# A change to a kernel

A Trainium2 kernel in raw Bass. Each change is traced through the code before it is run; then its result is given, and at the end why.

## The inputs

From the reference program:

~~~python
kernel_name = 'mk_flamingo_gated_d2_seqx_r8_46d15c'
~~~

The reference program's inputs, by name, type and shape:

~~~text
x: float32 [2, 256, 128]
ctx_1024: float32 [2, 512, 128]
mask_1x1xSxS2_bk0: bool [1, 1, 256, 512]
mask_BxSxS2_bk1: bool [2, 256, 512]
g_xattn: float32 [2]
g_ffn: float32 [2]
L0_xattn_Wq: float32 [128, 128]
L0_xattn_bq: float32 [128]
L0_xattn_Wk: float32 [128, 128]
L0_xattn_bk: float32 [128]
L0_xattn_Wv: float32 [128, 128]
L0_xattn_bv: float32 [128]
L0_xattn_Wo: float32 [128, 128]
L0_xattn_bo: float32 [128]
L0_ffn_weight: float32 [128, 128]
L1_xattn_W_Q: float32 [1024, 128]
L1_xattn_b_Q: float32 [1024]
L1_xattn_W_K: float32 [1024, 128]
L1_xattn_b_K: float32 [1024]
L1_xattn_W_V: float32 [1024, 128]
L1_xattn_b_V: float32 [1024]
L1_xattn_W_out: float32 [128, 1024]
L1_xattn_b_out: float32 [128]
L1_ffn_Wg: float32 [128, 32]
L1_ffn_W1: float32 [32, 128, 64]
L1_ffn_W2: float32 [32, 64, 128]
L1_ffn_W3: float32 [32, 128, 64]
L1_ffn_Ws1: float32 [128, 128]
L1_ffn_Ws2: float32 [128, 128]
L1_ffn_Ws3: float32 [128, 128]
~~~

## The kernel

This version passes the check below. Parts that the changes do not touch are left out, as marked.

~~~python
import concourse.bass as bass
from concourse import mybir
from contextlib import ExitStack
F32 = mybir.dt.float32
F32R = mybir.dt.float32r
BF16 = mybir.dt.bfloat16
U8 = mybir.dt.uint8
ALU = mybir.AluOpType
ACT = mybir.ActivationFunctionType
X = mybir.AxisListType.X
P = 128
B, SQ, SK = 2, 256, 512
TOK = B * SQ
NT = TOK // P
NC = B * SK // P
NQ = SQ // P
NK = SK // P
LN_EPS = 1e-5
COL, NCOLS = {}, 0
for _name, _n in (("bq0", 4), ("bk0", 4), ("bq1", 8), ("bk1", 8), ("gates", 4), ("lo_k", 1), ("lo_q", 1),
                  ("head_row", 4), ("neg_half", 4), ("bv0", 4), ("bv1", 8)):
    COL[_name], NCOLS = slice(NCOLS, NCOLS + _n), NCOLS + _n
FAR = 1.7e38
EXPERTS, HID, TOP = 32, 64, 4
CAP = 4 * TOK * TOP // EXPERTS
PAIRS = EXPERTS // 2
HALVES = PAIRS + 1
LEAD = 6
NS, NP, NCOL = 3, 6, 8
NV = 4
class Block:
    def __init__(self, m, layer, b, g, first):
        self.m, self.layer, self.b, self.g, self.first = m, layer, b, g, first
        self.heads, self.width, self.depth = ((4, 32, 8), (2, 64, 64))[layer]
        self.groups = (4, 8)[layer]
        self.units = self.heads * NQ
        self.end = first + self.units
        last = layer == 1 and b == B - 1 and g == self.groups - 1
        self.mix_at = self.end + (1 if last else (2, 3)[layer])
        self.copy_at = self.mix_at + (2 if layer == 1 and not last else 1)
        self.out_at = self.copy_at + 1
def make_blocks():
    blocks, first = [], 0
    for layer in range(2):
        for b in range(B):
            for g in range((4, 8)[layer]):
                blocks.append(Block(len(blocks), layer, b, g, first))
                first = blocks[-1].end
    return blocks
BLOCKS = make_blocks()
TOTAL = BLOCKS[-1].end
EXPERTS_AT = TOTAL + 2
LN01_AT = 6
Y_DONE = {(k.layer, k.b): k.out_at + 1 for k in BLOCKS if k.g == k.groups - 1}
def make_plan():
    before = [("k", 0), ("ln", 0, 0), ("q", 0), ("v", 0)]
    plan = {}
    ahead = ({"k": 13, "q": 11, "v": 10}, {"k": 11, "q": 9, "v": 4})
    for k in BLOCKS[1:]:
        for name, slots in ahead[k.layer].items():
            plan.setdefault(k.first - slots, []).append((name, k.m))
    plan.setdefault(4, []).append(("turn_fw",))
    plan.setdefault(LN01_AT + 5, []).append(("ln", 0, 1))
    for b in range(B):
        for o, job in ((4, ("ln", 1, b)), (7, ("rotate", b)), (11, ("turn_xq", b)), (13, ("ffn", b)),
                       (17, ("ln", 2, b))):
            plan.setdefault(Y_DONE[0, b] + o, []).append(job)
    after = {}
    for o, name in ((4, "ln"), (6, "logits"), (11, "rank"), (13, "turn_gate")):
        for b in range(B):
            job = (name, 3, b) if name == "ln" else (name, b)
            (after if b else plan).setdefault(Y_DONE[1, b] + o, []).append(job)
    order = before + [j for t in sorted(plan) for j in plan[t]] + [j for o in sorted(after) for j in after[o]]
    number = {j: n for n, j in enumerate(order)}
    last = [j for o in after for j in after[o]]
    place, count = {}, [0, 0]
    for j in order:
        i = 1 if j in last else number[j] % 2
        place[j] = (i, count[i])
        count[i] += 1
    highs, count = {}, 0
    for j in order:
        if j[0] in ("k", "q"):
            count += 1
            highs[j] = count
    return before, plan, after, number, place, highs
BEFORE, PLAN, AFTER, NUMBER, PLACE, HIGHS = make_plan()
MORE_ON_ACT = (36, 46, 48, 68, 70, 78, 80, 102, 110, 112)
SPREAD_STEP = 8
SPREAD_AT = [BLOCKS[12].first + 1 + 4 * i for i in range(EXPERTS // SPREAD_STEP)]
def on_act(u):
    return u % 2 == 1 or u in MORE_ON_ACT
def unit(u):
    k = [k for k in BLOCKS if k.first <= u < k.end][0]
    return (k, *divmod(u - k.first, NQ))
def build(nc, a, out):
    ctx = ExitStack()
    with ctx:
        def sb(name, shape, dt=F32):
            return ctx.enter_context(nc.sbuf_tensor(name, shape, dt))
        def sem(name):
            return ctx.enter_context(nc.semaphore(name))
        bank = [ctx.enter_context(nc.psum_tensor(f"bank{i}", [P, 512], F32)) for i in range(8)]
        score_bank = bank[0:2]
        turn_bank = bank[2:4]
        mix_bank, y_bank = bank[4], bank[7]
        job_banks = bank[5:7]
        u_bank, v_bank, g_bank, moe_bank = bank[0:2], bank[2:4], bank[5], (bank[4], bank[7])
        ident = sb("ident", [P, P])
        had = sb("had", [P, P])
        cols = sb("cols", [P, NCOLS])
        lo_k, lo_q = cols[:, COL["lo_k"]], cols[:, COL["lo_q"]]
        head_row, gates = cols[:, COL["head_row"]], cols[:, COL["gates"]]
        bq0, bk0, bv0, bq1, bk1, bv1 = (cols[:, COL[n]] for n in ("bq0", "bk0", "bv0", "bq1", "bk1", "bv1"))
        neg_half = cols[:, COL["neg_half"]]
        tanh_g = sb("tanh_g", [P, 4])
# ... lines 117 to 125 left out
        tmp = sb("tmp", [P, NQ, P])
        masked = sb("masked", [P, NS, SK])
        probs = sb("probs", [P, NP, SK])
        neg_max = sb("neg_max", [P, NCOL])
        sums = sb("sums", [P, NCOL])
        rsum = sb("rsum", [P, NCOL])
        probsT = sb("probsT", [P, 2, 4, NK, SQ])
        mixT = sb("mixT", [P, 2, SQ])
        val = sb("val", [P, NV, NK, P])
        high_k = sb("high_k", [P, SK], F32R)
        high_q = sb("high_q", [P, SQ], F32R)
        stack_f = sb("stack_f", [P, SQ])
        w0T = sb("w0T", [P, 4, 4, P])
        minus_bq0 = sb("minus_bq0", [P, 4])
        minus_bk0 = sb("minus_bk0", [P, 4])
        bo0 = sb("bo0", [P, P])
        m0_u8 = sb("m0_u8", [P, NQ, SK], U8)
        mask0 = sb("mask0", [P, NQ, SK], BF16)
        k0 = sb("k0", [P, 2, SK], F32R)
        q0 = sb("q0", [P, 2, 4, SQ], F32R)
        w1T = sb("w1T", [P, 8, 4, P])
        bo1 = sb("bo1", [P, P])
        m1_u8 = sb("m1_u8", [P, B, NQ, SK], U8)
        mask1 = sb("mask1", [P, B, NQ, SK], BF16)
        k1_high = sb("k1_high", [P, 2, SK], F32R)
        k1_low = sb("k1_low", [P, 2, SK], F32R)
        q1_split = sb("q1_split", [P, 2, 2, SQ], F32R)
        k1_both = sb("k1_both", [P, 2, 2, SK], F32R)
        q1 = sb("q1", [P, 2, 2, 2, SQ], F32R)
        q1_high, q1_both = q1[:, :, :, 0, :], q1[:, :, :, 1, :]
        fw = sb("fw", [P, P])
        fq = sb("fq", [P, P])
        fs = sb("fs", [P, 2, P])
        fcol = sb("fcol", [P, 4])
        fwT = sb("fwT", [P, P])
        xh = sb("xh", [P, NQ, P])
        xq = sb("xq", [P, NQ, P])
        xqT = sb("xqT", [P, SQ])
        qs = sb("qs", [P, 3, NQ])
        wg = sb("wg", [P, EXPERTS])
        we1 = sb("we1", [P, HALVES, P])
        we3 = sb("we3", [P, HALVES, P])
        we2 = sb("we2", [P, HALVES, P])
        lg = sb("lg", [P, NQ])
        ls = sb("ls", [P, NQ])
        lr = sb("lr", [P, NQ])
        ex = sb("ex", [P, NQ, EXPERTS])
        sc = sb("sc", [P, NQ, EXPERTS])
        top8 = sb("top8", [P, NQ, 8])
        above = sb("above", [P, NQ, EXPERTS])
        equal = sb("equal", [P, NQ, EXPERTS])
        run = sb("run", [P, NQ, EXPERTS])
# ... lines 178 to 194 left out
        warm_ready = sem("warm_ready")
        mask_ready = [sem("mask0_ready"), sem("mask1_ready")]
        tanh_ready = sem("tanh_ready")
        fw_ready = sem("fw_ready")
        dve_step = sem("dve_step")
        var_ready = sem("var_ready")
        rstd_ready = sem("rstd_ready")
        minus_ready = sem("minus_ready")
        xn_ready = sem("xn_ready")
        scored = sem("scored")
        maxed = sem("maxed")
        exped = sem("exped")
        recipped = sem("recipped")
        normed = sem("normed")
        turned = sem("turned")
        copied = [sem("copied0"), sem("copied1")]
        mixed = sem("mixed")
        mix_copied = sem("mix_copied")
        projected_out = sem("projected_out")
        job_done = sem("job_done")
        job_free = [sem("job_free0"), sem("job_free1")]
        half_done = sem("half_done")
        high_ready = sem("high_ready")
        k_stacked = [sem("k_stacked0"), sem("k_stacked1")]
        q_stacked = [sem("q_stacked0"), sem("q_stacked1")]
        q0_ready = sem("q0_ready")
        y_used = sem("y_used")
        xq_ready = sem("xq_ready")
        lmax_ready = sem("lmax_ready")
        sel_ready = sem("sel_ready")
        spread_ready = sem("spread_ready")
        wgt_ready = sem("wgt_ready")
        gate_copied = sem("gate_copied")
        gateT_ready = sem("gateT_ready")
        u_ready = sem("u_ready")
        v_ready = sem("v_ready")
        g_ready = sem("g_ready")
        silu_ready = sem("silu_ready")
        prod_ready = sem("prod_ready")
        hid_ready = sem("hid_ready")
        down_done = sem("down_done")
        stored = sem("stored")
        LN = {(0, 0): 0, (0, 1): 1, (1, 0): 2, (2, 0): 3, (1, 1): 4, (2, 1): 5, (3, 0): 6, (3, 1): 7}
        def ln_tiles(n, b):
            return range(NQ * b, NQ * b + NQ)
        def xn_count(n, b):
            return NQ * (LN[n, b] + 1)
        def freed(job):
            return job_free[PLACE[job][0]], PLACE[job][1] + 1
        block = ctx.enter_context(nc.Block())
        @block.sync
        def _(sp):
            sp.dma_start(x_sb[:, 0:NQ, :], a["x"][:, 0:NQ, :]).then_inc(ld["x0"], 16)
            sp.dma_start(ctxT[:, 0:SK], a["ctxT"][:, 0:SK]).then_inc(ld["ctx0"], 16)
            sp.dma_start(m0_u8[:, :, :], a["mask0"]).then_inc(ld["m0"], 16)
            sp.dma_start(bo0[:, :], a["L0_xattn_bo"].partition_broadcast(P)).then_inc(ld["bo0"], 16)
            sp.dma_start(w0T[:, 1:4, :, :], a["w0T"][:, 1:4, :, :]).then_inc(ld["w0"], 16)
            sp.dma_start(fw[:, :], a["L0_ffn_weight"]).then_inc(ld["fw"], 16)
            sp.dma_start(x_sb[:, NQ:NT, :], a["x"][:, NQ:NT, :]).then_inc(ld["x1"], 16)
            sp.dma_start(ctxT[:, SK:2 * SK], a["ctxT"][:, SK:2 * SK]).then_inc(ld["ctx1"], 16)
            sp.dma_start(had[:, :], a["hadamard"]).then_inc(ld["had"], 16)
            sp.dma_start(m1_u8[:, :, :, :], a["mask1"]).then_inc(ld["m1"], 16)
            sp.dma_start(w1T[:, :, :, :], a["w1T"]).then_inc(ld["w1"], 16)
            sp.dma_start(bo1[:, :], a["L1_xattn_b_out"].partition_broadcast(P)).then_inc(ld["bo1"], 16)
            sp.dma_start(wg[:, :], a["L1_ffn_Wg"]).then_inc(ld["moe"], 16)
            for w, name in ((we1, "we1"), (we3, "we3"), (we2, "we2")):
                sp.dma_start(w[:, :, :], a[name]).then_inc(ld["moe"], 16)
            own = [slice(64 * h, 64 * h + 64) for h in range(2)]
            def stack_k(k):
                i = k.m % 2
                sp.wait_ge(*freed(("k", k.m)))
                sp.wait_ge(scored, BLOCKS[k.m - 2].end)
                for h in range(2):
                    sp.dma_start(k1_both[own[h], i, h, :].bitcast(F32), k1_low[own[h], i, :].bitcast(F32)).then_inc(k_stacked[i], 16)
                    sp.dma_start(k1_both[own[1 - h], i, h, :].bitcast(F32), k1_high[own[h], i, :].bitcast(F32)).then_inc(k_stacked[i], 16)
            def stack_q(k):
                i = k.m % 2
                sp.wait_ge(*freed(("q", k.m)))
                sp.wait_ge(scored, BLOCKS[k.m - 2].end)
                for h in range(2):
                    for copy in range(2):
                        sp.dma_start(q1[own[h], i, h, copy, :].bitcast(F32),
                                     q1_split[own[h], i, 0, :].bitcast(F32)).then_inc(q_stacked[i], 16)
                    sp.dma_start(q1_both[own[1 - h], i, h, :].bitcast(F32),
                                 q1_split[own[h], i, 1, :].bitcast(F32)).then_inc(q_stacked[i], 16)
            for t in sorted(PLAN):
                for j in PLAN[t]:
                    if j[0] in ("k", "q") and BLOCKS[j[1]].layer == 1:
                        (stack_k if j[0] == "k" else stack_q)(BLOCKS[j[1]])
            for b in range(B):
                sp.wait_ge(y_used, 5 + b)
                sp.dma_start(out.rearrange("b (t p) d -> p b t d", p=P)[:, b, :, :],
                             x_sb[:, NQ * b:NQ * b + NQ, :]).then_inc(stored, 16)
            sp.wait_ge(stored, 16 * B)
        @block.gpsimd
        def _(pool):
            late = [0]
            def publish_late(ins):
                late[0] += 1
                ins.then_inc(late_ready, 1)
                pool.wait_ge(late_ready, late[0])
            def rstd_of(n, b):
                pool.wait_ge(var_ready, LN[n, b] + 1)
                ts = ln_tiles(n, b)
                cols = slice(ts[0], ts[-1] + 1)
                pool.tensor_tensor(rstd[:, cols], veps[:, cols], neg_half[:, cols], ALU.pow).then_inc(rstd_ready, 1)
            def norm(u):
                pool.wait_ge(recipped, u + 1)
                p = probs[:, u % NP, :]
                pool.tensor_scalar(p, p, rsum[:, u % NCOL:u % NCOL + 1], 1.0, ALU.mult, ALU.mult).then_inc(normed, 1)
            def q_stack(m):
                pool.wait_ge(*freed(("q", m)))
                if m >= 2:
                    pool.wait_ge(scored, BLOCKS[m - 2].end)
                for j in range(4):
                    pool.tensor_scalar(q0[:, m % 2, j, :], stack_f[:, :], head_row[:, j:j + 1], 1.0,
                                       ALU.mult, ALU.mult).then_inc(q0_ready, 1)
            pool.memset(warm[:, :], 0.0).then_inc(warm_ready, 1)
            publish_late(pool.memset(val[:, :, :, :], 0.0))
            publish_late(pool.memset(q1_high[64:P, :, 0, :].bitcast(F32), 0.0))
            publish_late(pool.memset(q1_high[0:64, :, 1, :].bitcast(F32), 0.0))
            pool.wait_ge(ld["cols"], 16)
            rstd_of(0, 0)
# ... lines 318 to 320 left out
            for t in range(-LEAD, TOTAL):
                if 0 <= t + LEAD - 3 < TOTAL:
                    norm(t + LEAD - 3)
                for job in PLAN.get(t - 1, ()):
                    if job[0] == "q" and BLOCKS[job[1]].layer == 0:
                        q_stack(job[1])
                if t == LN01_AT + 1:
# ... lines 328 to 333 left out
                if t == Y_DONE[1, 0] + 2:
                    rstd_of(3, 0)
                if t >= 12 and t % 2 == 0 and t < 12 + 2 * B * NQ:
                    pool.wait_ge(ld["m1"], 16)
                    b, i = divmod((t - 12) // 2, NQ)
# ... lines 339 to 349 left out
        def _(act):
# ... lines 351 to 353 left out
            def exp(u):
                act.wait_ge(maxed, u + 1)
                if u >= NP:
                    act.wait_ge(turned, u - NP + 1)
                if u >= NCOL:
                    act.wait_ge(recipped, u - NCOL + 1)
                c = u % NCOL
                act.activation(probs[:, u % NP, :], masked[:, u % NS, :], ACT.Exp, scale=-1.0,
                               bias=neg_max[:, c:c + 1], accum_out=sums[:, c:c + 1]).then_inc(exped, 1)
            def copy_turned(u):
                k, h, qt = unit(u)
                act.wait_ge(turned, u + 1)
                if k.m >= 2:
                    act.wait_ge(mixed, k.m - 1)
                act.activation(probsT[:, k.m % 2, h, :, qt * P:qt * P + P],
                               turn_bank[u % 2][:, :].rearrange("p (k q) -> p k q", q=P),
                               ACT.Copy).then_inc(copied[u % 2], 1)
            def mix_copy(k):
                act.wait_ge(mixed, k.m + 1)
                if k.m >= 2:
                    act.wait_ge(projected_out, k.m - 1)
                act.activation(mixT[:, k.m % 2, :], mix_bank[:, 0:SQ], ACT.Identity,
                               bias=(bv0, bv1)[k.layer][:, k.g:k.g + 1]).then_inc(mix_copied, 1)
            def job(j):
                name, n = j[0], NUMBER[j]
                if name in ("v", "ffn", "rank"):
                    return
                job_bank, free = job_banks[PLACE[j][0]], job_free[PLACE[j][0]]
                act.wait_ge(job_done, n + 1)
                if name in ("k", "q"):
                    k = BLOCKS[j[1]]
                    cols = SK if name == "k" else SQ
                    i, row = k.m % 2, slice(k.g, k.g + 1)
                    if k.layer == 0:
                        high, sign, bias = ((high_q, lo_q, minus_bq0), (high_k, lo_k, minus_bk0))[name == "k"]
                        if k.m == 0:
                            act.wait_ge(minus_ready, 2)
                        else:
                            act.wait_ge(*freed((name, k.m - 1)))
                        act.activation(high[:, :], job_bank[:, 0:cols], ACT.Identity, bias=bias[:, row],
                                       scale=sign[:, 0:1]).then_inc(high_ready, 1)
                        return
                    bias = (bq1, bk1)[name == "k"]
                    act.wait_ge(scored, BLOCKS[k.m - 2].end)
                    high = k1_high[:, i, :] if name == "k" else q1_split[:, i, 0, :]
                    act.activation(high, job_bank[:, 0:cols], ACT.Identity, bias=bias[:, row]).then_inc(high_ready, 1)
                elif name == "ln":
                    ts = ln_tiles(*j[1:])
                    act.activation(xnT[:, j[1] % 3, ts[0] * P:(ts[-1] + 1) * P], job_bank[:, 0:len(ts) * P],
                                   ACT.Copy).then_inc(free, 1)
                elif name == "rotate":
                    act.activation(xh[:, :, :].rearrange("p t c -> p (t c)"), job_bank[:, 0:SQ], ACT.Copy).then_inc(free, 1)
                elif name == "turn_fw":
                    act.activation(fwT[:, :], job_bank[:, 0:P], ACT.Copy).then_inc(free, 1)
                elif name == "turn_xq":
                    act.activation(xqT[:, :], job_bank[:, 0:SQ], ACT.Copy).then_inc(free, 1)
                elif name == "logits":
                    act.wait_ge(lmax_ready, j[1] + 1)
                    for t in range(NQ):
                        ins = act.activation(ex[:, t, :], job_bank[:, t * EXPERTS:(t + 1) * EXPERTS], ACT.Exp,
                                             bias=lg[:, t:t + 1], accum_out=ls[:, t:t + 1])
                        ins.then_inc(*((free, 1) if t == NQ - 1 else (half_done, 1)))
                elif name == "turn_gate":
                    act.activation(gate_full[:, :], job_bank[0:2 * EXPERTS, 0:SQ], ACT.Copy).then_inc(gate_copied, 1)
                    act.activation(gate_hi[:, :], job_bank[0:2 * EXPERTS, 0:SQ], ACT.Copy).then_inc(free, 1)
            act.wait_ge(warm_ready, 1)
            act.activation(warm[:, :], warm[:, :], ACT.Exp)
            act.wait_ge(ld["cols"], 16)
# ... lines 422 to 424 left out
            def attend(t):
                for k in BLOCKS:
                    if t == k.copy_at:
                        mix_copy(k)
                for j in PLAN.get(t - 1, ()):
                    job(j)
                if 0 <= t + LEAD - 2 < TOTAL:
                    exp(t + LEAD - 2)
                if 0 <= t - 1 < TOTAL and on_act(t - 1):
                    copy_turned(t - 1)
            for t in range(-LEAD, EXPERTS_AT):
# ... lines 436 to 456 left out
        def _(dve):
            steps = [0]
            def step(ins):
                steps[0] += 1
                ins.then_inc(dve_step, 1)
                dve.wait_ge(dve_step, steps[0])
            def steps_of(instructions):
                for ins in instructions:
                    steps[0] += 1
                    ins.then_inc(dve_step, 1)
                dve.wait_ge(dve_step, steps[0])
            def ln_stats(n, b):
                ts = ln_tiles(n, b)
                steps_of([dve.bn_stats(stats[:, t, :], x_sb[:, t, :]) for t in ts])
                steps_of([dve.bn_aggr(mv[:, t, :], stats[:, t, :]) for t in ts])
                cols = slice(ts[0], ts[-1] + 1)
                dve.tensor_scalar(veps[:, cols], mv[:, cols, 1], LN_EPS, None, ALU.add).then_inc(var_ready, 1)
            def ln_norm(n, b):
                dve.wait_ge(rstd_ready, LN[n, b] + 1)
                for t in ln_tiles(n, b):
                    dve.tensor_scalar(xn[:, t, :], x_sb[:, t, :], mv[:, t, 0:1], rstd[:, t:t + 1],
                                      ALU.subtract, ALU.mult).then_inc(xn_ready, 1)
            def add_y(layer, b, bias, gate):
                x = x_sb[:, NQ * b:NQ * b + NQ, :]
                y = (moe_bank[b][:, 0:SQ] if layer == 2 else y_bank[:, b * SQ:b * SQ + SQ]).rearrange("p (t c) -> p t c", c=P)
                if bias is not None:
                    step(dve.tensor_tensor(tmp[:, :, :], y, bias[:, :].unsqueeze(1).to_broadcast([P, NQ, P]), ALU.add))
                    y = tmp[:, :, :]
                dve.scalar_tensor_tensor(out=x, in0=y, scalar=tanh_g[:, gate:gate + 1], in1=x,
                                         op0=ALU.mult, op1=ALU.add).then_inc(y_used, 1)
                dve.wait_ge(y_used, 2 * layer + b + 1)
            def mask_max(u):
                k, h, qt = unit(u)
                dve.wait_ge(scored, u + 1)
                if u >= NS:
                    dve.wait_ge(exped, u - NS + 1)
                mask = mask0[:, qt, :] if k.layer == 0 else mask1[:, k.b, qt, :]
                c = u % NCOL
                dve.tensor_tensor_reduce(out=masked[:, u % NS, :], in0=score_bank[u % 2][:, :], in1=mask,
                                         scale=-float(k.depth) ** -0.5, scalar=3.0e38, op0=ALU.add, op1=ALU.min,
                                         accum_out=neg_max[:, c:c + 1]).then_inc(maxed, 1)
            def recip(u):
                c = u % NCOL
                dve.wait_ge(exped, u + 1)
                if u >= NCOL:
                    dve.wait_ge(normed, u - NCOL + 1)
                dve.reciprocal(rsum[:, c:c + 1], sums[:, c:c + 1]).then_inc(recipped, 1)
            def copy_turned(u):
                k, h, qt = unit(u)
                dve.wait_ge(turned, u + 1)
                if k.m >= 2:
                    dve.wait_ge(mixed, k.m - 1)
                dve.tensor_copy(probsT[:, k.m % 2, h, :, qt * P:qt * P + P],
                                turn_bank[u % 2][:, :].rearrange("p (k q) -> p k q", q=P)).then_inc(copied[u % 2], 1)
            def job(j):
                name, n = j[0], NUMBER[j]
                job_bank, free = job_banks[PLACE[j][0]], job_free[PLACE[j][0]]
                if name == "v":
                    k = BLOCKS[j[1]]
                    dve.wait_ge(job_done, n + 1)
                    if k.m >= NV:
                        dve.wait_ge(mixed, k.m - NV + 1)
                    if k.layer == 0:
                        dst = val[:, k.m % NV, :, :].rearrange("p k (j c) -> p k j c", c=32)[:, :, :, 0:8]
                        src = job_bank[:, :].rearrange("p (k j c) -> p k j c", j=4, c=32)[:, :, :, 0:8]
                    else:
                        dst = val[:, k.m % NV, :, :]
                        src = job_bank[:, :].rearrange("p (k c) -> p k c", c=P)
                    dve.tensor_copy(dst, src).then_inc(free, 1)
                elif name in ("k", "q"):
                    k = BLOCKS[j[1]]
                    i, row = k.m % 2, slice(k.g, k.g + 1)
                    if k.layer == 0:
                        if name == "k":
                            if k.m >= 2:
                                dve.wait_ge(scored, BLOCKS[k.m - 2].end)
                            dst, high, bias = k0[:, i, :], high_k, bk0
                        else:
                            if k.m >= 1:
                                dve.wait_ge(q0_ready, 4 * k.m)
                            dst, high, bias = stack_f[:, :], high_q, bq0
                        cols = SK if name == "k" else SQ
                        dve.wait_ge(high_ready, HIGHS[j])
                        dve.scalar_tensor_tensor(out=dst, in0=job_bank[:, 0:cols], scalar=bias[:, row],
                                                 in1=high[:, :].bitcast(F32), op0=ALU.add, op1=ALU.add).then_inc(free, 1)
                        return
                    dve.wait_ge(scored, BLOCKS[k.m - 2].end)
                    dve.wait_ge(high_ready, HIGHS[j])
                    if name == "k":
                        low, bank_in, bias, high = k1_low[:, i, :], job_bank[:, :], bk1, k1_high[:, i, :]
                    else:
                        low, bank_in, bias, high = q1_split[:, i, 1, :], job_bank[:, 0:SQ], bq1, q1_split[:, i, 0, :]
                    dve.scalar_tensor_tensor(out=low, in0=bank_in, scalar=bias[:, row], in1=high.bitcast(F32),
                                             op0=ALU.add, op1=ALU.subtract).then_inc(free, 1)
            def quantise(b, part):
                inv = qs[:, 2, :].unsqueeze(2).to_broadcast([P, NQ, P])
                scl = qs[:, 1, :].unsqueeze(2).to_broadcast([P, NQ, P])
                rounder = 1.5 * 2.0 ** 23
                if part == 0:
                    dve.wait_ge(*freed(("rotate", b)))
                    step(dve.tensor_reduce(qs[:, 0, :], xh[:, :, :], X, ALU.max, apply_absolute_value=True))
                    step(dve.tensor_scalar(qs[:, 1, :], qs[:, 0, :], 1e-5, 1.0 / 7.0, ALU.max, ALU.mult))
                    step(dve.reciprocal(qs[:, 2, :], qs[:, 1, :]))
                    step(dve.tensor_tensor(tmp[:, :, :], xh[:, :, :], inv, ALU.mult))
                    step(dve.tensor_scalar(tmp[:, :, :], tmp[:, :, :], rounder, -rounder, ALU.add, ALU.add))
                else:
                    step(dve.tensor_scalar(tmp[:, :, :], tmp[:, :, :], -8.0, 7.0, ALU.max, ALU.min))
                    step(dve.tensor_tensor(tmp[:, :, :], tmp[:, :, :], scl, ALU.mult))
                    step(dve.tensor_tensor(tmp[:, :, :], tmp[:, :, :], xh[:, :, :], ALU.subtract))
                    dve.tensor_tensor(xq[:, :, :], xh[:, :, :], tmp[:, :, :], ALU.add).then_inc(xq_ready, 1)
            def ternary(part):
                if part == 0:
                    dve.wait_ge(ld["fw"], 16)
                    step(dve.tensor_reduce(fcol[:, 0:1], fw[:, :], X, ALU.add, apply_absolute_value=True))
                    step(dve.tensor_scalar(fcol[:, 1:2], fcol[:, 0:1], 1.0 / P, 1e-5, ALU.mult, ALU.max))
                    step(dve.reciprocal(fcol[:, 2:3], fcol[:, 1:2]))
# ... lines 573 to 606 left out
            def router(b, o):
# ... lines 608 to 615 left out
                if o == 7 - b:
                    dve.wait_ge(job_done, NUMBER["logits", b] + 1)
                    job_bank = job_banks[PLACE["logits", b][0]]
                    logits = job_bank[:, 0:NQ * EXPERTS].rearrange("p (t e) -> p t e", e=EXPERTS)
                    dve.tensor_reduce(lg[:, :], logits, X, ALU.max, negate=True).then_inc(lmax_ready, 1)
                if o == 8:
                    dve.wait_ge(late_ready, 7)
# ... lines 623 to 655 left out
            dve.wait_ge(ld["cols"], 16)
            for dst, bias, sign in ((minus_bk0, bk0, lo_k), (minus_bq0, bq0, lo_q)):
                dve.tensor_scalar(dst[:, :], bias[:, :], sign[:, 0:1], None, ALU.mult).then_inc(minus_ready, 1)
            dve.wait_ge(ld["x0"], 16)
            ln_stats(0, 0)
# ... lines 661 to 665 left out
            for t in range(-LEAD, EXPERTS_AT):
# ... lines 667 to 672 left out
                for j in PLAN.get(t - 1, ()):
                    job(j)
                if 0 <= t - 1 < TOTAL and not on_act(t - 1):
                    copy_turned(t - 1)
                if t in (-4, -3, -2):
# ... lines 678 to 686 left out
            for b in range(B):
                for p in range(HALVES):
# ... lines 689 to 694 left out
                    if p < PAIRS:
# ... lines 696 to 698 left out
                        dve.tensor_tensor(hidT[:, i, :], g_bank[:, 0:SQ], prod[:, i, :], ALU.mult).then_inc(hid_ready, 1)
                    else:
                        dve.tensor_tensor(hidT[:, i, :], v_bank[i][:, 0:SQ], silu[:, i, :], ALU.mult).then_inc(hid_ready, 1)
                    if b == 0:
# ... lines 703 to 706 left out
        def _(pe):
            def turn_tiles(dst, tiles, rows=P):
                for t, src in enumerate(tiles):
                    ins = pe.transpose(dst[0:rows, t * P:t * P + P], src, ident[:, :])
                return ins
            def job(j):
                name, (i, before) = j[0], PLACE[j]
# ... lines 714 to 716 left out
                if name in ("k", "q", "v"):
                    k = BLOCKS[j[1]]
                    wT = (w0T, w1T)[k.layer][:, k.g, :, :]
                    if k.b == 0:
                        pe.wait_ge(ld["w1" if k.layer else "w0" if k.g else "w00"], 16)
                    if name != "q":
                        pe.wait_ge(ld[f"ctx{k.b}"], 16)
                    if name == "q":
                        pe.wait_ge(*freed(("ln", 2 * k.layer, k.b)))
                        ins = pe.matmul(job_bank[:, 0:SQ], wT[:, 0, :], xnT[:, 2 * k.layer, k.b * SQ:k.b * SQ + SQ],
                                        start=True, stop=True)
                    elif name == "k":
                        ins = pe.matmul(job_bank[:, :], wT[:, 1, :], ctxT[:, k.b * SK:k.b * SK + SK], start=True, stop=True)
                    else:
                        for i in range(NK):
                            c = (k.b * NK + i) * P
                            ins = pe.matmul(job_bank[:, i * P:i * P + P], ctxT[:, c:c + P], wT[:, 2, :], start=True, stop=True)
                elif name == "ln":
                    pe.wait_ge(xn_ready, xn_count(*j[1:]))
                    ins = turn_tiles(job_bank, [xn[:, t, :] for t in ln_tiles(*j[1:])])
                elif name == "rotate":
# ... lines 738 to 740 left out
                    for t in range(NQ):
                        c = b * SQ + t * P
                        ins = pe.matmul(job_bank[:, t * P:t * P + P], xnT[:, 1, c:c + P], had[:, :], start=True, stop=True)
                elif name == "turn_xq":
                    pe.wait_ge(xq_ready, j[1] + 1)
# ... lines 746 to 749 left out
                elif name == "ffn":
                    pe.wait_ge(*freed(("turn_fw",)))
                    pe.wait_ge(*freed(("turn_xq", j[1])))
                    for t in range(NQ):
                        ins = pe.matmul(job_bank[:, t * P:t * P + P], xqT[:, t * P:t * P + P], fwT[:, :], start=True, stop=True)
                elif name == "logits":
                    pe.wait_ge(ld["moe"], 16 * 4)
                    pe.wait_ge(*freed(("ln", 3, j[1])))
                    for t in range(NQ):
                        c = j[1] * SQ + t * P
                        ins = pe.matmul(job_bank[:, t * EXPERTS:(t + 1) * EXPERTS], xnT[:, 0, c:c + P], wg[:, :],
                                        start=True, stop=True)
                elif name == "rank":
                    pe.wait_ge(sel_ready, j[1] + 1)
                    for i in range(NQ):
                        t = j[1] * NQ + i
                        for s in range(t + 1):
                            ins = pe.matmul(job_bank[:, i * EXPERTS:(i + 1) * EXPERTS],
                                            (before_b if s == t else ones_b)[:, :], sel_b[:, s, :],
                                            start=(s == 0), stop=(s == t))
                else:
                    pe.wait_ge(wgt_ready, 2 * j[1] + 2)
                    ins = turn_tiles(job_bank, [wgt[:, t, :, :].rearrange("p a e -> p (a e)") for t in range(NQ)],
                                     rows=2 * EXPERTS)
                ins.then_inc(job_done, 1)
            def scores(u):
                k, h, qt = unit(u)
                dst = score_bank[u % 2][:, :]
                i, q = k.m % 2, slice(qt * P, qt * P + P)
                pe.wait_ge(*freed(("k", k.m)))
                if u >= 2:
                    pe.wait_ge(maxed, u - 1)
                if k.layer == 0:
                    pe.wait_ge(q0_ready, 4 * k.m + h + 1)
                    pe.matmul(dst, q0[:, i, h, q], k0[:, i, :], start=True, stop=True).then_inc(scored, 1)
                else:
                    pe.wait_ge(late_ready, 3)
                    pe.wait_ge(k_stacked[i], 64 * ((k.m - 8) // 2 + 1))
                    pe.wait_ge(q_stacked[i], 96 * ((k.m - 8) // 2 + 1))
                    pe.matmul(dst, q1_high[:, i, h, q], k1_high[:, i, :], start=True, stop=False)
                    pe.matmul(dst, q1_both[:, i, h, q], k1_both[:, i, h, :], start=False, stop=True).then_inc(scored, 1)
            def turn(u):
                pe.wait_ge(normed, u + 1)
                if u >= 2:
                    pe.wait_ge(copied[u % 2], u // 2)
                turn_tiles(turn_bank[u % 2], [probs[:, u % NP, i * P:i * P + P] for i in range(NK)]).then_inc(turned, 1)
            def mix(k):
                for i in range(2):
                    pe.wait_ge(copied[i], k.end // 2)
                pe.wait_ge(*freed(("v", k.m)))
                if k.m >= 1:
                    pe.wait_ge(mix_copied, k.m)
                w = k.width
                for i in range(NK):
                    for h in range(k.heads):
                        ins = pe.matmul(mix_bank[w * h:w * h + w, 0:SQ], val[:, k.m % NV, i, w * h:w * h + w],
                                        probsT[:, k.m % 2, h, i, :], start=(i == 0), stop=(i == NK - 1))
                ins.then_inc(mixed, 1)
            def project_out(k):
                pe.wait_ge(mix_copied, k.m + 1)
                if k.g == 0 and (k.layer or k.b):
                    pe.wait_ge(y_used, 2 * k.layer + k.b)
                for t in range(NQ):
                    c = k.b * SQ + t * P
                    ins = pe.matmul(y_bank[:, c:c + P], mixT[:, k.m % 2, t * P:t * P + P],
                                    (w0T, w1T)[k.layer][:, k.g, 3, :], start=(k.g == 0 and t == 0),
                                    stop=(k.g == k.groups - 1), skip_group_check=True)
                ins.then_inc(projected_out, 1)
            for j in BEFORE:
# ... lines 819 to 821 left out
            def attend(t):
                if 0 <= t + LEAD < TOTAL:
                    scores(t + LEAD)
                for j in PLAN.get(t, ()):
                    job(j)
                for k in BLOCKS:
                    if t == k.mix_at:
                        mix(k)
                    if t == k.out_at:
                        project_out(k)
                if 0 <= t < TOTAL:
                    turn(t)
            for t in range(-LEAD, EXPERTS_AT):
                attend(t)
            def down(n):
                b, p = divmod(n, HALVES)
                pe.wait_ge(hid_ready, n + 1)
                for t in range(NQ):
                    ins = pe.matmul(moe_bank[b][:, t * P:t * P + P], hidT[:, n % 2, t * P:t * P + P], we2[:, p, :],
                                    start=(p == 0 and t == 0), stop=(p == PAIRS), skip_group_check=True)
                ins.then_inc(down_done, 1)
            pe.wait_ge(maxed, TOTAL)
# ... lines 844 to 846 left out
            for b in range(B):
                xT = xnT[:, 0, b * SQ:b * SQ + SQ]
                for p in range(HALVES):
# ... lines 850 to 855 left out
                    if n >= 2:
                        pe.wait_ge(silu_ready, n - 1)
                    pe.matmul(u_bank[i][:, 0:SQ], we1[:, p, :], xT, start=True, stop=True).then_inc(u_ready, 1)
                    if n >= 2:
                        pe.wait_ge(hid_ready, n - 1)
                    pe.matmul(v_bank[i][:, 0:SQ], we3[:, p, :], xT, start=True, stop=True).then_inc(v_ready, 1)
                    if p < PAIRS:
                        if p == 0:
# ... lines 864 to 866 left out
                        pe.matmul(g_bank[:, 0:SQ], spread[:, 2 * p:2 * p + 2, :].rearrange("p e h -> p (e h)"),
                                  gateT[:, b * SQ:b * SQ + SQ], start=True, stop=True).then_inc(g_ready, 1)
                    if n >= 1:
                        down(n - 1)
# ... lines 871 to 874 left out
def lay_out(inputs, np):
    f = {n: np.asarray(v) for n, v in inputs.items()}
    new = {}
    new["x"] = f["x"].reshape(NT, P, P).transpose(1, 0, 2)
    new["ctxT"] = f["ctx_1024"].reshape(B * SK, P).T
    new["mask0"] = f["mask_1x1xSxS2_bk0"].reshape(NQ, P, SK).transpose(1, 0, 2)
    new["mask1"] = f["mask_BxSxS2_bk1"].reshape(B, NQ, P, SK).transpose(2, 0, 1, 3)
    w0T = np.zeros((P, 4, 4, P), np.float32)
    for i, n in enumerate(("L0_xattn_Wq", "L0_xattn_Wk")):
        w = f[n].reshape(4, 32, P).transpose(2, 0, 1)
        w0T[:, :, i, :] = np.tile(w, (1, 1, 4))
# ... lines 886 to 899 left out
    for n, w in (("bq0", "L0_xattn_bq"), ("bk0", "L0_xattn_bk")):
        cols[:, COL[n]] = np.tile(f[w].reshape(4, 32).T, (4, 1))
    for n, w in (("bq1", "L1_xattn_b_Q"), ("bk1", "L1_xattn_b_K")):
        cols[:, COL[n]] = f[w].reshape(8, P).T
    cols.reshape(4, 32, NCOLS)[:, 0:8, COL["bv0"]] = f["L0_xattn_bv"].reshape(4, 4, 8).transpose(1, 2, 0)
# ... lines 905 to 917 left out
    for n in ("L0_xattn_bo", "L0_ffn_weight", "L1_xattn_b_out", "L1_ffn_Wg"):
        new[n] = f[n]
    return new
def kernel(**inputs):
    import numpy as _np
    import concourse.bacc as _bacc
    from concourse import mybir as _mybir
    from concourse.bass_utils import run_bass_kernel_spmd as _run
    nc = _bacc.Bacc("TRN2", target_bir_lowering=False, num_devices=1)
    arrays, args = {}, {}
    def give(name, array):
        arrays[f"in_{name}"] = array
        args[name] = nc.dram_tensor(f"in_{name}", array.shape, _mybir.dt.from_np(array.dtype), kind="ExternalInput").ap()
    for name, array in lay_out(inputs, _np).items():
        give(name, _np.ascontiguousarray(array))
    out = nc.dram_tensor("out_0", (2, 256, 128), _mybir.dt.float32, kind="ExternalOutput").ap()
    build(nc, args, out)
    r = _run(nc, [arrays], core_ids=[0])
    return r.results[0]["out_0"]
~~~

## The check

Each version is built for the chip and then run in the instruction-level simulator with its race detector on. The run must end, and the outputs must be finite and agree with the reference within bounds. A version can fail by a data race, a semaphore race, a deadlock, NaN or inf, wrong values, a read of memory that it has not written, or a refusal by the build. The simulator fills memory that was never written with NaN and refuses most reads of bytes that still belong to an earlier tile.

## Change 1, to the kernel above

~~~diff
--- before.py
+++ after.py
@@ -28,6 +28,7 @@
 LEAD = 6
 NS, NP, NCOL = 3, 6, 8
 NV = 4
+NKQ = 3
 class Block:
     def __init__(self, m, layer, b, g, first):
         self.m, self.layer, self.b, self.g, self.first = m, layer, b, g, first
@@ -55,9 +56,11 @@
 def make_plan():
     before = [("k", 0), ("ln", 0, 0), ("q", 0), ("v", 0)]
     plan = {}
-    ahead = ({"k": 13, "q": 11, "v": 10}, {"k": 11, "q": 9, "v": 4})
+    ahead = ({"k": 13, "q": 11, "v": 10}, {"k": 13, "q": 11, "v": 4})
     for k in BLOCKS[1:]:
         for name, slots in ahead[k.layer].items():
+            if name == "q" and k.layer == 1 and k.g == 0:
+                slots = 9
             plan.setdefault(k.first - slots, []).append((name, k.m))
     plan.setdefault(4, []).append(("turn_fw",))
     plan.setdefault(LN01_AT + 5, []).append(("ln", 0, 1))
@@ -90,6 +93,8 @@
 SPREAD_AT = [BLOCKS[12].first + 1 + 4 * i for i in range(EXPERTS // SPREAD_STEP)]
 def on_act(u):
     return u % 2 == 1 or u in MORE_ON_ACT
+def turns_of_stack(m):
+    return (m - 8) // NKQ + 1
 def unit(u):
     k = [k for k in BLOCKS if k.first <= u < k.end][0]
     return (k, *divmod(u - k.first, NQ))
@@ -147,11 +152,11 @@
         bo1 = sb("bo1", [P, P])
         m1_u8 = sb("m1_u8", [P, B, NQ, SK], U8)
         mask1 = sb("mask1", [P, B, NQ, SK], BF16)
-        k1_high = sb("k1_high", [P, 2, SK], F32R)
+        k1_high = sb("k1_high", [P, NKQ, SK], F32R)
         k1_low = sb("k1_low", [P, 2, SK], F32R)
         q1_split = sb("q1_split", [P, 2, 2, SQ], F32R)
-        k1_both = sb("k1_both", [P, 2, 2, SK], F32R)
-        q1 = sb("q1", [P, 2, 2, 2, SQ], F32R)
+        k1_both = sb("k1_both", [P, NKQ, 2, SK], F32R)
+        q1 = sb("q1", [P, NKQ, 2, 2, SQ], F32R)
         q1_high, q1_both = q1[:, :, :, 0, :], q1[:, :, :, 1, :]
         fw = sb("fw", [P, P])
         fq = sb("fq", [P, P])
@@ -215,8 +220,8 @@
         job_free = [sem("job_free0"), sem("job_free1")]
         half_done = sem("half_done")
         high_ready = sem("high_ready")
-        k_stacked = [sem("k_stacked0"), sem("k_stacked1")]
-        q_stacked = [sem("q_stacked0"), sem("q_stacked1")]
+        k_stacked = [sem(f"k_stacked{i}") for i in range(NKQ)]
+        q_stacked = [sem(f"q_stacked{i}") for i in range(NKQ)]
         q0_ready = sem("q0_ready")
         y_used = sem("y_used")
         xq_ready = sem("xq_ready")
@@ -261,22 +266,22 @@
                 sp.dma_start(w[:, :, :], a[name]).then_inc(ld["moe"], 16)
             own = [slice(64 * h, 64 * h + 64) for h in range(2)]
             def stack_k(k):
-                i = k.m % 2
+                i, s = k.m % 2, k.m % NKQ
                 sp.wait_ge(*freed(("k", k.m)))
-                sp.wait_ge(scored, BLOCKS[k.m - 2].end)
+                sp.wait_ge(scored, BLOCKS[k.m - NKQ].end)
                 for h in range(2):
-                    sp.dma_start(k1_both[own[h], i, h, :].bitcast(F32), k1_low[own[h], i, :].bitcast(F32)).then_inc(k_stacked[i], 16)
-                    sp.dma_start(k1_both[own[1 - h], i, h, :].bitcast(F32), k1_high[own[h], i, :].bitcast(F32)).then_inc(k_stacked[i], 16)
+                    sp.dma_start(k1_both[own[h], s, h, :].bitcast(F32), k1_low[own[h], i, :].bitcast(F32)).then_inc(k_stacked[s], 16)
+                    sp.dma_start(k1_both[own[1 - h], s, h, :].bitcast(F32), k1_high[own[h], s, :].bitcast(F32)).then_inc(k_stacked[s], 16)
             def stack_q(k):
-                i = k.m % 2
+                i, s = k.m % 2, k.m % NKQ
                 sp.wait_ge(*freed(("q", k.m)))
-                sp.wait_ge(scored, BLOCKS[k.m - 2].end)
+                sp.wait_ge(scored, BLOCKS[k.m - NKQ].end)
                 for h in range(2):
                     for copy in range(2):
-                        sp.dma_start(q1[own[h], i, h, copy, :].bitcast(F32),
-                                     q1_split[own[h], i, 0, :].bitcast(F32)).then_inc(q_stacked[i], 16)
-                    sp.dma_start(q1_both[own[1 - h], i, h, :].bitcast(F32),
-                                 q1_split[own[h], i, 1, :].bitcast(F32)).then_inc(q_stacked[i], 16)
+                        sp.dma_start(q1[own[h], s, h, copy, :].bitcast(F32),
+                                     q1_split[own[h], i, 0, :].bitcast(F32)).then_inc(q_stacked[s], 16)
+                    sp.dma_start(q1_both[own[1 - h], s, h, :].bitcast(F32),
+                                 q1_split[own[h], i, 1, :].bitcast(F32)).then_inc(q_stacked[s], 16)
             for t in sorted(PLAN):
                 for j in PLAN[t]:
                     if j[0] in ("k", "q") and BLOCKS[j[1]].layer == 1:
@@ -394,8 +399,13 @@
                                        scale=sign[:, 0:1]).then_inc(high_ready, 1)
                         return
                     bias = (bq1, bk1)[name == "k"]
-                    act.wait_ge(scored, BLOCKS[k.m - 2].end)
-                    high = k1_high[:, i, :] if name == "k" else q1_split[:, i, 0, :]
+                    if name == "k":
+                        act.wait_ge(scored, BLOCKS[k.m - NKQ].end)
+                        high = k1_high[:, k.m % NKQ, :]
+                    else:
+                        if k.m >= 10:
+                            act.wait_ge(q_stacked[(k.m - 2) % NKQ], 96 * turns_of_stack(k.m - 2))
+                        high = q1_split[:, i, 0, :]
                     act.activation(high, job_bank[:, 0:cols], ACT.Identity, bias=bias[:, row]).then_inc(high_ready, 1)
                 elif name == "ln":
                     ts = ln_tiles(*j[1:])
@@ -540,11 +550,14 @@
                         dve.scalar_tensor_tensor(out=dst, in0=job_bank[:, 0:cols], scalar=bias[:, row],
                                                  in1=high[:, :].bitcast(F32), op0=ALU.add, op1=ALU.add).then_inc(free, 1)
                         return
-                    dve.wait_ge(scored, BLOCKS[k.m - 2].end)
                     dve.wait_ge(high_ready, HIGHS[j])
                     if name == "k":
-                        low, bank_in, bias, high = k1_low[:, i, :], job_bank[:, :], bk1, k1_high[:, i, :]
+                        if k.m >= 10:
+                            dve.wait_ge(k_stacked[(k.m - 2) % NKQ], 64 * turns_of_stack(k.m - 2))
+                        low, bank_in, bias, high = k1_low[:, i, :], job_bank[:, :], bk1, k1_high[:, k.m % NKQ, :]
                     else:
+                        if k.m >= 10:
+                            dve.wait_ge(q_stacked[(k.m - 2) % NKQ], 96 * turns_of_stack(k.m - 2))
                         low, bank_in, bias, high = q1_split[:, i, 1, :], job_bank[:, 0:SQ], bq1, q1_split[:, i, 0, :]
                     dve.scalar_tensor_tensor(out=low, in0=bank_in, scalar=bias[:, row], in1=high.bitcast(F32),
                                              op0=ALU.add, op1=ALU.subtract).then_inc(free, 1)
@@ -784,10 +797,11 @@
                     pe.matmul(dst, q0[:, i, h, q], k0[:, i, :], start=True, stop=True).then_inc(scored, 1)
                 else:
                     pe.wait_ge(late_ready, 3)
-                    pe.wait_ge(k_stacked[i], 64 * ((k.m - 8) // 2 + 1))
-                    pe.wait_ge(q_stacked[i], 96 * ((k.m - 8) // 2 + 1))
-                    pe.matmul(dst, q1_high[:, i, h, q], k1_high[:, i, :], start=True, stop=False)
-                    pe.matmul(dst, q1_both[:, i, h, q], k1_both[:, i, h, :], start=False, stop=True).then_inc(scored, 1)
+                    s = k.m % NKQ
+                    pe.wait_ge(k_stacked[s], 64 * turns_of_stack(k.m))
+                    pe.wait_ge(q_stacked[s], 96 * turns_of_stack(k.m))
+                    pe.matmul(dst, q1_high[:, s, h, q], k1_high[:, s, :], start=True, stop=False)
+                    pe.matmul(dst, q1_both[:, s, h, q], k1_both[:, s, h, :], start=False, stop=True).then_inc(scored, 1)
             def turn(u):
                 pe.wait_ge(normed, u + 1)
                 if u >= 2:
~~~

### Trace

1. The diff in order.
   - `NKQ = 3` is new.
   - The layer 1 lead becomes k 13, q 11, v 4, with q at 9 when `k.g == 0`.
   - `turns_of_stack(m)` is new.
   - `k1_high`, `k1_both` and `q1` grow from 2 to 3 slots. `k1_low` and `q1_split` stay at 2.
   - `k_stacked` and `q_stacked` become three semaphores each.
   - `stack_k` and `stack_q` use `s = k.m % NKQ` for the grown buffers and wait on `BLOCKS[k.m - NKQ].end`.
   - ACT waits on `scored` of m-3 for k, and on `q_stacked` of m-2 for q.
   - DVE loses its `scored` wait and gains `k_stacked` or `q_stacked` of m-2.
   - `scores` reads slot `s` and waits by `turns_of_stack`.

2. Slot arithmetic. Layer 0 has blocks 0..7 of 8 units (0..63), and layer 1 has blocks 8..23 of 4 units (64..127). Slots: m=8 → 2, 9 → 0, 10 → 1, 11 → 2, 23 → 2. Turns: 8, 9, 10 → 1; 11 → 2; 23 → 6. Slot 2 is used by 8, 11, 14, 17, 20, 23, which is six turns. Each k stack gives 4 × 16 = 64 and each q stack 6 × 16 = 96, matching the waits.

3. Can ACT overwrite `k1_high` early? For m=11, slot 2, it waits `scored >= BLOCKS[8].end` = 68. The last score of block 8 lies behind PE's waits on `freed(("k", 8))`, `k_stacked[2] >= 64` and `q_stacked[2] >= 96`. DVE's read, the DMA reads and the matmul reads of block 8 are therefore over. For m=23 the wait is `BLOCKS[20].end` = 116, with the same chain.

4. Does the removed DVE `scored` wait expose `k1_low`? DVE writes slot m%2, whose last readers are the two low DMAs of m-2. For m=10 it waits `k_stacked[2] >= 64` (block 8); for m=23, `k_stacked[0] >= 320` (block 21, turn 5). The Trainium skill's DMA page says that only the full increment means all data has landed, and this is the full count. The write is ordered.

5. `q1_split` half 0 is written by ACT and read by DVE and by the DMAs of m-2. The new ACT wait asks for the full `q_stacked` of m-2, and SP issued that stack only after `freed(("q", m-2))`, DVE's completed read. Half 1, written by DVE, has the same wait. For m=8 and 9 no earlier layer 1 writer exists. These rewrites are closed.

6. Could another stack's increments satisfy a wait too soon? The next user of the semaphore of m-2 is m+1, and `stack_k(m+1)` first waits `scored >= BLOCKS[m-2].end`, which needs PE's full-count wait on m-2. It also needs `freed` of m+1, which follows DVE's wait at m. For q, the same argument passes through ACT by `high_ready`. No partial count is shared.

7. Are the third slots' zero halves written? `q1_high[64:P, :, 0, :]` and `q1_high[0:64, :, 1, :]` keep `:` over slots, so all three are cleared. PE waits `late_ready` 3. The DMAs write `own[h]` of copy 0 and both halves of copy 1, bytes the memsets do not touch. Every byte that `scores` reads has a writer.

8. Job order and cycles. k8 is at 51; ln(2,0) at 37+17 = 54; q8 at 55, appended before k9 at 55. q9 is at 57. k16 is at 83, ln(2,1) at 69+17 = 86, q16 then k17 at 87, q17 at 89. No q precedes its layer norm, and SP walks the same plan.
   For k(m), ACT at first-12 needs unit first-9, scored by PE at first-15. q at first-11 needs the stack of m-2, issued eight slots earlier.
   At the end k23 is at 111, q23 at 113, rank(0) at 114, v22 and turn_gate(0) at 116. `PLACE`, `NUMBER` and `HIGHS` are recomputed. The release of the ffn and rank banks lies in omitted lines, but ffn(1) at 82 is still followed by one k/q job and v14 at 84. No cycle appears.

9. Does the growth fit? It is 2048 (`k1_high`) + 4096 (`k1_both`) + 4096 (`q1`) = 10,240 bytes per partition. The Trainium skill's SBUF page gives about 208 KiB usable on trn2, which is 212,992 bytes. Printed allocations before the change:
   - `ident` through `rsum`: 20,792.
   - `probsT` 32,768, `mixT` 2,048, `val` 8,192: 63,800.
   - `high_k`, `high_q`, `stack_f` 4,096; `w0T` 8,192; two minus columns 32; `bo0` 512; masks 3,072: 79,704.
   - `k0` 4,096, `q0` 8,192, `w1T` 16,384, `bo1` 512, layer 1 masks 6,144: 115,032.
   - `k1_high`, `k1_low`, `q1_split` 12,288; `k1_both` and `q1` 16,384: 143,704.
   - `fw` through `wg`: 5,800. Three expert weights of 17 × 128 × 4: 26,112. Printed router tiles: 1,368. Total 176,984.

   After the change the printed part is 187,224.

10. The other declarations are omitted, but uses bound several, if they are separate tensors. `x_sb` (4 × 128) 2,048, `ctxT` (1024) 4,096, `xn` 2,048 and `xnT` (3 × 512) 6,144 make 14,336 in fp32: 201,560. Against the page's about 208 KiB, that leaves about 11,400.
    `silu`, `prod` and `hidT` hold two slots of 256: 6,144 in fp32. `spread` holds 32 × 64 elements, 4,096 at two bytes or 8,192 at four. `gateT` has 512 columns, at least 1,024. `gate_full` and `gate_hi` have 256 columns, about 1,536 or more. `wgt` is 512 in fp32. These make 13,312 at the smaller dtypes, about 1,880 over. Before the change the same estimate is 204,632, which fits. Views onto other buffers could lower the figure, and the printed lines do not decide that.

11. Forecast. The ordering closes everywhere examined; the riskiest new access is ACT's write of `q1_split` half 0, closed by its `q_stacked` wait for m-2. The outstanding fault is capacity: 10 KiB is added where about 8 KiB appears free. It would be met first, at the build, but it rests on inferred dtypes and no aliasing. A refusal for space is somewhat more likely than a pass.

Verdict before the run: the build refuses it (chance of passing: 45 in 100).

### Result

The version passed the check. It also gave the right result on a Trainium2 chip.

## Why change 1 passed

A near version deadlocked:

~~~text
DeadlockException: Deadlock detected!
simulate(): machine quiescent with 23 timeline(s) still parked — deadlock:
  core 0 I-1030: parked on SemWait { wait: SyncWait { sync_type: semaphore, id: 138, ant_name: Some("job_done"), wait_mode: sem_ge_imm, wait_value: Some(33), wait_reg: None }, receive_overhead_ns: 8 }
  core 0 I-2294: parked on SemWait { wait: SyncWait { sync_type: semaphore, id: 142, ant_name: Some("high_ready"), wait_mode: sem_ge_imm, wait_value: Some(18), wait_reg: None }, receive_overhead_ns: 7 }
[cut]
~~~

From that version to this one:

~~~diff
--- before.py
+++ after.py
@@ -60,4 +60,6 @@
     for k in BLOCKS[1:]:
         for name, slots in ahead[k.layer].items():
+            if name == "q" and k.layer == 1 and k.g == 0:
+                slots = 9
             plan.setdefault(k.first - slots, []).append((name, k.m))
     plan.setdefault(4, []).append(("turn_fw",))
~~~

The easiest place to break is the first query job of each layer 1 batch. The PE job waits `pe.wait_ge(*freed(("ln", 2 * k.layer, k.b)))`, and the same PE queue must earlier issue that layer-norm turn.

With `Y_DONE[0, 0]` = 37, `("ln", 2, 0)` is at 54. At the new lead of 11, block 8's q would sit at 64 − 11 = 53, ahead of it, so PE would wait for work further down its own stream. For batch 1 it would be 85 against 86. The line `slots = 9`, under `k.g == 0`, puts them at 55 and 87.

The near version lacks that line, and its message fits. With q at 53, `("q", 8)` has `NUMBER` 32, so ACT's wait is `job_done` 33. `HIGHS` is 16 for layer 0, then 17 for k and 18 for q of block 8, so DVE's wait is `high_ready` 18. The message prints no engine names, so those two are likely ACT and DVE, and PE's own parked wait lies in the cut. The rule comes from the code: an engine's stream must not wait for a job it issues later.

The reused buffers are ordered by `scored` of m-3 and the full `k_stacked`/`q_stacked` counts of m-2.

The trace in hindsight. Step 10 and the weighing in step 11 went wrong. Step 10 said "if they are separate tensors", added inferred dtypes for undeclared names, and reached "about 1,880 over". Step 11 then ranked that above the closed ordering. Step 9's sum recounts correctly: 187,224 of about 212,800 bytes, leaving about 25,600. The printed lines show no overflow, and step 10 itself noted that aliasing was undecided, so no refusal was established. Which omitted declaration makes it fit is not printed.

Step 8 did visit the real risk: q8 at 55 after 54, q16 at 87 after 86. Its "issued eight slots earlier" is not general: q10 is at 61, six after q8 at 55, and q18 at 93 is six after q16. The order still holds. The ordering steps 3 to 7 stand.

To carry over. When a change moves a job earlier in a fixed plan, compare its new slot with the slot of each job it waits for on the same engine, above all for the first block of each batch. A space total resting on undeclared sizes does not outweigh ordering that closes.
